# FFN activation quantisation: rounding offset moved from the transposed-tile evacuation into the down projection, with fp16 weights and immediate activation biases

A Trainium2 kernel in raw Bass, reviewed for correctness before it was run.

## The reference

~~~python
import numpy as np
import jax
import jax.numpy as jnp
def _softmax(x, axis=-1):
    return jax.nn.softmax(x, axis=axis)
def _gelu(x):
    return jax.nn.gelu(x, approximate=True)
def _silu(x):
    return jax.nn.silu(x)
def _sigmoid(x):
    return jax.nn.sigmoid(x)
def _layernorm(x, axis=-1, eps=1e-05):
    m = jnp.mean(x, axis=axis, keepdims=True)
    v = jnp.var(x, axis=axis, keepdims=True)
    return (x - m) / jnp.sqrt(v + eps)
def _scatter_add(tgt, idx, src, axis=0):
    return tgt.at[idx].add(src)
def _segment_sum(src, seg, n):
    return jax.ops.segment_sum(src, seg, n)
kernel_name = 'mk_decoder_preln_d1_seqx_r8_86ae63'
def setup_inputs(seed: int=0):
    np.random.seed(seed)
    _w = jnp.asarray
    def _rec_inputs():
        import jax
        import jax.numpy as jnp
        _rk = jax.random.key(seed)
        x = 7.22e-05 + 1 * jax.random.normal(jax.random.fold_in(_rk, 1), (32, 128, 128), jnp.float32)
        _lenS = 128 - jax.random.randint(jax.random.fold_in(_rk, 7), (32,), 0, max(1, 128 // 4) + 1, jnp.int32)
        _lenS2 = 128 - jax.random.randint(jax.random.fold_in(_rk, 8), (32,), 0, max(1, 128 // 4) + 1, jnp.int32)
        _ctx_1024P = jax.random.normal(jax.random.fold_in(_rk, 11), (32, 16, 128), jnp.float32)
        _ctx_1024c = jax.random.dirichlet(jax.random.fold_in(_rk, 511), 0.3 * jnp.ones((16,), jnp.float32), (32, 128))
        _ctx_1024t = jnp.einsum('bsk,bkd->bsd', _ctx_1024c, _ctx_1024P)
        _ctx_1024t = _ctx_1024t * jax.lax.rsqrt(jnp.mean(jnp.square(_ctx_1024t)) + 1e-12) * 0.953939
        ctx_1024 = 4.13588e-05 + 0.999923 * (_ctx_1024t + 0.3 * jax.random.normal(jax.random.fold_in(_rk, 611), (32, 128, 128), jnp.float32))
        _validS = jnp.arange(128)[None, :] < _lenS[:, None]
        _validS2 = jnp.arange(128)[None, :] < _lenS2[:, None]
        _causal = jnp.tril(jnp.ones((128, 128), dtype=bool))
        mask_BxSxS2_ik0 = jnp.where(jnp.broadcast_to(_validS2[:, None, :], (32, 128, 128)), 0, 1).astype(jnp.int32)
        return (x, ctx_1024, mask_BxSxS2_ik0)
    x, ctx_1024, mask_BxSxS2_ik0 = _rec_inputs()
    def _L0_attn_setup():
        import math
        import jax, jax.numpy as jnp
        import numpy as np
        LN_EPS = 1e-05
        def _relative_sinusoidal(t, hd, dtype):
            pos = jnp.arange(-(t - 1), t, dtype=dtype)[:, None]
            div = jnp.exp(jnp.arange(0, hd, 2, dtype=dtype) * (-math.log(10000.0) / hd))
            pe = jnp.zeros((2 * t - 1, hd), dtype=dtype)
            pe = pe.at[:, 0::2].set(jnp.sin(pos * div))
            pe = pe.at[:, 1::2].set(jnp.cos(pos * div))
            return pe
        key = jax.random.key(seed)
        ks = jax.random.split(key, 4)
        b, t, dim, H = (2, 256, 128, 16)
        hd = dim // H
        s = 0.02
        return {'x': jax.random.normal(ks[0], (b, t, dim), jnp.float32), 'ln_g': jnp.ones((dim,), jnp.float32), 'ln_b': jnp.zeros((dim,), jnp.float32), 'w_qkv': jax.random.normal(ks[1], (dim, 3 * dim), jnp.float32) * s, 'b_qkv': jnp.zeros((3 * dim,), jnp.float32), 'w_rel': jax.random.normal(ks[2], (hd, H), jnp.float32) * s, 'w_out': jax.random.normal(ks[3], (dim, dim), jnp.float32) * s, 'b_out': jnp.zeros((dim,), jnp.float32)}
    _L0_attn_all = _L0_attn_setup()
    _L0_attn_in = {k: v for k, v in _L0_attn_all.items() if k in ('ln_g', 'ln_b', 'w_qkv', 'b_qkv', 'w_rel', 'w_out', 'b_out')}
    del _L0_attn_all
    def _L0_xattn_setup():
        import jax, jax.numpy as jnp
        import numpy as np
        D_MODEL = 128
        NHEAD = 16
        HEAD_DIM = D_MODEL // NHEAD
        B, S = (4, 256)
        NEG_INF = -1000000000.0
        key = jax.random.key(seed)
        ks = jax.random.split(key, 12)
        s = 1.0 / np.sqrt(D_MODEL)
        inp = {'query': jax.random.normal(ks[0], (B, S, D_MODEL), jnp.float32), 'key': jax.random.normal(ks[1], (B, S, D_MODEL), jnp.float32), 'value': jax.random.normal(ks[2], (B, S, D_MODEL), jnp.float32), 'mask': jnp.broadcast_to(jnp.tril(jnp.ones((S, S), jnp.int32)), (B, S, S)), 'Wq': jax.random.normal(ks[3], (D_MODEL, D_MODEL), jnp.float32) * s, 'bq': jnp.zeros((D_MODEL,), jnp.float32), 'Wk': jax.random.normal(ks[4], (D_MODEL, D_MODEL), jnp.float32) * s, 'bk': jnp.zeros((D_MODEL,), jnp.float32), 'Wv': jax.random.normal(ks[5], (D_MODEL, D_MODEL), jnp.float32) * s, 'bv': jnp.zeros((D_MODEL,), jnp.float32), 'Wo': jax.random.normal(ks[6], (D_MODEL, D_MODEL), jnp.float32) * s, 'bo': jnp.zeros((D_MODEL,), jnp.float32)}
        return inp
    _L0_xattn_all = _L0_xattn_setup()
    _L0_xattn_in = {k: v for k, v in _L0_xattn_all.items() if k in ('Wq', 'bq', 'Wk', 'bk', 'Wv', 'bv', 'Wo', 'bo')}
    del _L0_xattn_all
    def _L0_ffn_setup():
        import jax, jax.numpy as jnp
        import numpy as np
        HIDDEN = 128
        INNER = 512
        def _weight_quant(w):
            scale = 1.0 / jnp.clip(jnp.mean(jnp.abs(w)), 1e-05)
            wq = jnp.clip(jnp.round(w * scale), -1.0, 1.0) / scale
            return w + jax.lax.stop_gradient(wq - w)
        def _act_quant(x):
            scale = 127.0 / jnp.clip(jnp.max(jnp.abs(x), axis=-1, keepdims=True), 1e-05)
            xq = jnp.clip(jnp.round(x * scale), -128.0, 127.0) / scale
            return x + jax.lax.stop_gradient(xq - x)
        def _bitlinear(x, w):
            return jnp.einsum('bsi,oi->bso', _act_quant(x), _weight_quant(w))
        key = jax.random.key(seed)
        k0, k1, k2, k3 = jax.random.split(key, 4)
        x = jax.random.normal(k0, (4, 256, HIDDEN), dtype=jnp.float32)
        w_gate = jax.random.normal(k1, (INNER, HIDDEN), dtype=jnp.float32) / np.sqrt(HIDDEN)
        w_up = jax.random.normal(k2, (INNER, HIDDEN), dtype=jnp.float32) / np.sqrt(HIDDEN)
        w_down = jax.random.normal(k3, (HIDDEN, INNER), dtype=jnp.float32) / np.sqrt(INNER)
        return {'x': x, 'w_gate': w_gate, 'w_up': w_up, 'w_down': w_down}
    _L0_ffn_all = _L0_ffn_setup()
    _L0_ffn_in = {k: v for k, v in _L0_ffn_all.items() if k in ('w_gate', 'w_up', 'w_down')}
    del _L0_ffn_all
    return {'x': x, 'ctx_1024': ctx_1024, 'mask_BxSxS2_ik0': mask_BxSxS2_ik0, 'L0_attn_ln_g': _L0_attn_in['ln_g'], 'L0_attn_ln_b': _L0_attn_in['ln_b'], 'L0_attn_w_qkv': _L0_attn_in['w_qkv'], 'L0_attn_b_qkv': _L0_attn_in['b_qkv'], 'L0_attn_w_rel': _L0_attn_in['w_rel'], 'L0_attn_w_out': _L0_attn_in['w_out'], 'L0_attn_b_out': _L0_attn_in['b_out'], 'L0_xattn_Wq': _L0_xattn_in['Wq'], 'L0_xattn_bq': _L0_xattn_in['bq'], 'L0_xattn_Wk': _L0_xattn_in['Wk'], 'L0_xattn_bk': _L0_xattn_in['bk'], 'L0_xattn_Wv': _L0_xattn_in['Wv'], 'L0_xattn_bv': _L0_xattn_in['bv'], 'L0_xattn_Wo': _L0_xattn_in['Wo'], 'L0_xattn_bo': _L0_xattn_in['bo'], 'L0_ffn_w_gate': _L0_ffn_in['w_gate'], 'L0_ffn_w_up': _L0_ffn_in['w_up'], 'L0_ffn_w_down': _L0_ffn_in['w_down']}
def reference(x, ctx_1024, mask_BxSxS2_ik0, L0_attn_ln_g, L0_attn_ln_b, L0_attn_w_qkv, L0_attn_b_qkv, L0_attn_w_rel, L0_attn_w_out, L0_attn_b_out, L0_xattn_Wq, L0_xattn_bq, L0_xattn_Wk, L0_xattn_bk, L0_xattn_Wv, L0_xattn_bv, L0_xattn_Wo, L0_xattn_bo, L0_ffn_w_gate, L0_ffn_w_up, L0_ffn_w_down):
    import jax
    import jax.numpy as jnp
    def _L0_attn_ref(x, ln_g, ln_b, w_qkv, b_qkv, w_rel, w_out, b_out):
        import math
        import jax, jax.numpy as jnp
        import numpy as np
        LN_EPS = 1e-05
        def _relative_sinusoidal(t, hd, dtype):
            pos = jnp.arange(-(t - 1), t, dtype=dtype)[:, None]
            div = jnp.exp(jnp.arange(0, hd, 2, dtype=dtype) * (-math.log(10000.0) / hd))
            pe = jnp.zeros((2 * t - 1, hd), dtype=dtype)
            pe = pe.at[:, 0::2].set(jnp.sin(pos * div))
            pe = pe.at[:, 1::2].set(jnp.cos(pos * div))
            return pe
        b, t, dim = x.shape
        hd, H = w_rel.shape
        scale = hd ** (-0.5)
        mu = jnp.mean(x, axis=-1, keepdims=True)
        var = jnp.mean(jnp.square(x - mu), axis=-1, keepdims=True)
        xn = (x - mu) * jax.lax.rsqrt(var + LN_EPS) * ln_g + ln_b
        qkv = (xn @ w_qkv + b_qkv).reshape(b, t, 3, H, hd)
        qkv = jnp.transpose(qkv, (2, 0, 3, 1, 4))
        q, k, v = (qkv[0], qkv[1], qkv[2])
        scores = jnp.einsum('bhqd,bhkd->bhqk', q, k) * scale
        rel_pe = _relative_sinusoidal(t, hd, scores.dtype)
        rel_bias = rel_pe @ w_rel
        idx = jnp.arange(t)[:, None] - jnp.arange(t)[None, :] + (t - 1)
        bias = jnp.transpose(rel_bias[idx], (2, 0, 1))[None]
        attn = jax.nn.softmax(scores + bias, axis=-1)
        out = jnp.einsum('bhqk,bhkd->bhqd', attn, v)
        out = jnp.transpose(out, (0, 2, 1, 3)).reshape(b, t, dim)
        return out @ w_out + b_out
    def _L0_xattn_ref(query, key, value, mask, Wq, bq, Wk, bk, Wv, bv, Wo, bo):
        import jax, jax.numpy as jnp
        import numpy as np
        D_MODEL = 128
        NHEAD = 16
        HEAD_DIM = D_MODEL // NHEAD
        B, S = (4, 256)
        NEG_INF = -1000000000.0
        b, sq, d = query.shape
        scale = np.float32(1.0 / np.sqrt(HEAD_DIM))
        def proj(x, W, bias):
            y = jnp.einsum('bsd,ed->bse', x, W) + bias
            return y.reshape(b, -1, NHEAD, HEAD_DIM).transpose(0, 2, 1, 3)
        q = proj(query, Wq, bq)
        k = proj(key, Wk, bk)
        v = proj(value, Wv, bv)
        scores = jnp.einsum('bhqd,bhkd->bhqk', q, k) * scale
        scores = jnp.where(mask[:, None, :, :] == 0, jnp.float32(NEG_INF), scores)
        attn = jax.nn.softmax(scores, axis=-1)
        out = jnp.einsum('bhqk,bhkd->bhqd', attn, v)
        out = out.transpose(0, 2, 1, 3).reshape(b, sq, d)
        return jnp.einsum('bsd,ed->bse', out, Wo) + bo
    def _L0_ffn_ref(x, w_gate, w_up, w_down):
        import jax, jax.numpy as jnp
        import numpy as np
        HIDDEN = 128
        INNER = 512
        def _weight_quant(w):
            scale = 1.0 / jnp.clip(jnp.mean(jnp.abs(w)), 1e-05)
            wq = jnp.clip(jnp.round(w * scale), -1.0, 1.0) / scale
            return w + jax.lax.stop_gradient(wq - w)
        def _act_quant(x):
            scale = 127.0 / jnp.clip(jnp.max(jnp.abs(x), axis=-1, keepdims=True), 1e-05)
            xq = jnp.clip(jnp.round(x * scale), -128.0, 127.0) / scale
            return x + jax.lax.stop_gradient(xq - x)
        def _bitlinear(x, w):
            return jnp.einsum('bsi,oi->bso', _act_quant(x), _weight_quant(w))
        gate = jax.nn.silu(_bitlinear(x, w_gate))
        up = _bitlinear(x, w_up)
        return _bitlinear(gate * up, w_down)
    x = x + _L0_attn_ref(_layernorm(x, axis=-1), L0_attn_ln_g, L0_attn_ln_b, L0_attn_w_qkv, L0_attn_b_qkv, L0_attn_w_rel, L0_attn_w_out, L0_attn_b_out)
    x = x + _L0_xattn_ref(_layernorm(x, axis=-1), ctx_1024, ctx_1024, mask_BxSxS2_ik0, L0_xattn_Wq, L0_xattn_bq, L0_xattn_Wk, L0_xattn_bk, L0_xattn_Wv, L0_xattn_bv, L0_xattn_Wo, L0_xattn_bo)
    x = x + _L0_ffn_ref(_layernorm(x, axis=-1), L0_ffn_w_gate, L0_ffn_w_up, L0_ffn_w_down)
    return x
_drawn_inputs = setup_inputs
def setup_inputs(seed=0):
    import zlib
    import numpy as np
    out = dict(_drawn_inputs(seed))
    spreads = {'L0_attn_ln_g': (1.0, 0.6),
     'L0_attn_ln_b': (0.0, 0.8),
     'L0_attn_b_qkv': (0.0, 0.367),
     'L0_attn_b_out': (0.0, 0.1),
     'L0_xattn_bq': (0.0, 0.306),
     'L0_xattn_bk': (0.0, 0.8),
     'L0_xattn_bv': (0.0, 0.1),
     'L0_xattn_bo': (0.0, 0.1)}
    factors = {'L0_attn_w_qkv': 7.91, 'L0_attn_w_rel': 8.0}
    for name, (base, spread) in spreads.items():
        noise = np.random.default_rng([zlib.crc32(name.encode()), seed]).standard_normal(out[name].shape)
        drawn = base * np.exp(spread * noise) if base else spread * noise
        out[name] = jnp.asarray(drawn.astype(out[name].dtype))
    for name, factor in factors.items():
        out[name] = (out[name] * factor).astype(out[name].dtype)
    return out
~~~

## The kernel before

This version passed the check below.

Parts that the change does not touch are left out, as marked.

~~~python
from contextlib import ExitStack
import numpy as np
import concourse.bass as bass
from concourse import mybir
F32 = mybir.dt.float32
BF16 = mybir.dt.bfloat16
F16 = mybir.dt.float16
I32 = mybir.dt.int32
ALU = mybir.AluOpType
ACT = mybir.ActivationFunctionType
AX = mybir.AxisListType
B, S, D, H, HD, F = 32, 128, 128, 16, 8, 512
CH = 4
HC = H // CH
PARTS = 3
QK_ROWS = PARTS * PARTS * HD
REL_PAIRS = ((0, 3), (1, 2), (2, 1))
REL_ROWS = sum(n for _, n in REL_PAIRS) * HD
A_ROWS = {"S": QK_ROWS + REL_ROWS, "X": QK_ROWS}
M_ROWS = 2
EPS = 1e-5
BIG = -1e30
ROUND32 = 1.5 * 2.0 ** 23
ROUND16 = 1536.0
STEPS = [(t, t) for t in range(-1, B + 10)]
CONST_COLS = 8
V_COPIES = 4
STACKS = 2
GROUP = 4
CTX_TURN, MASK_TURN, X_TURN = 0, 2, 1
ONES, IDENT, V_AUG_S, POOL_CONST = 2, 5, 14, 17
SCALED, QK_BIAS, REL_SPLIT, V_BIAS, DVE_CONST = 1, 6, 12, 15, 17
ABS_SUM, MEAN_W, FFN_CONST = 1, 2, 15
PE_SUMS, PE_CONST = 3, 5
X_FIRST = (0, 2, 8)
WARM, WARM_BATCHES = 4, 4
BIASED = (0, 1, 2, 3)
STACK_LOADS = 2 * len(REL_PAIRS) + 2
class Step:
    def __init__(self, s, x):
        self.first = {"S": s, "X": x, "F": x}
    def of(self, stage, lag):
        first = self.first[stage]
        return first - lag if first is not None and 0 <= first - lag < B else None
START = Step(0, None)
def layer(nc, x, ctx, mask, w_self, w_cross, w_ffn, w_down, cols, w_out_s, w_out_x, bo_rows,
          rel_w, rel_const, scratch, scratch_rel, out):
    es = ExitStack()
    with es:
        def sb(name, shape, dt=F32):
            return es.enter_context(nc.sbuf_tensor(name, shape, dt))
        def sem(name):
            return es.enter_context(nc.semaphore(name))
        x_all = sb("x_all", [S, B, D])
        w_qkv = {"S": sb("w_self_sb", [D, 3, D]), "X": sb("w_cross_sb", [D, 3, D])}
        w_o = {"S": sb("w_out_s_sb", [D, D]), "X": sb("w_out_x_sb", [D, D])}
        w_raw = sb("w_raw", [D, 3, F])
        w_tern = sb("w_tern", [D, 3, F], BF16)
        col = sb("col", [D, CONST_COLS])
        bo = sb("bo", [S, 2, D])
        shift = {"S": sb("shift_s", [S, D]), "X": sb("shift_x", [S, D])}
        qk_bias = {"S": sb("qk_bias_s", [D, 2]), "X": sb("qk_bias_x", [D, 2])}
        v_bias = sb("v_bias", [D, 2])
        v_bias_wide = sb("v_bias_wide", [D, 2, S])
        ident = sb("ident", [128, 128])
        ident_bf = sb("ident_bf", [128, 128], BF16)
        ident_h = sb("ident_h", [128, 128], F16)
        ones = sb("ones", [128, 128])
        first_act = sb("first_act", [128, 1])
        round16 = sb("round16", [128, 1])
        minus_round16 = sb("minus_round16", [128, 1])
        y_step2 = sb("y_step2", [S, 1])
        minus_half = sb("minus_half", [128, 1])
        abs_sum = sb("abs_sum", [D, 3])
        mean_w = sb("mean_w", [D, 3])
        inv_mean_w = sb("inv_mean_w", [D, 3])
        half_gate = sb("half_gate", [D, 1])
        half_gate_up = sb("half_gate_up", [D, 2])
        ones_bf = sb("ones_bf", [128, 128], BF16)
        relw = sb("relw", [D, 2])
        relc = sb("relc", [D, 3, S])
        rel_rest = sb("rel_rest", [D, 2, S])
        rel_parts = sb("rel_parts", [D, 2, PARTS, S], BF16)
        mask_in = sb("mask_in", [S, B, S], I32)
        ctxT = sb("ctxT", [D, B, S])
        stack_q = {a: sb(f"stack_q_{a}", [128, STACKS, H * S], BF16) for a in "SX"}
        stack_k = {a: sb(f"stack_k_{a}", [128, STACKS, H * S], BF16) for a in "SX"}
        v_aug = {a: sb(f"v_aug_{a}", [S, V_COPIES, H // 2, 4, 16]) for a in "SX"}
        mask_bias = sb("mask_bias", [S, 2, S], BF16)
# ... lines 90 to 100 left out
        neg_maxT = {a: sb(f"neg_maxT_{a}", [M_ROWS * H, S], BF16) for a in "SX"}
        probs = {a: sb(f"probs_{a}", [S, CH, HC * S]) for a in "SX"}
        o_raw = {a: sb(f"o_raw_{a}", [128, 2, S]) for a in "SX"}
        neg_mean = {k: sb(f"neg_mean_{k}", [S, 1]) for k in "SXF"}
        biased = sb("biased", [S, CH, HC, S], BF16)
        inv_sum = {a: sb(f"inv_sum_{a}", [S, H]) for a in "SX"}
        o_norm = {a: sb(f"o_norm_{a}", [S, H, HD]) for a in "SX"}
        oT = {a: sb(f"oT_{a}", [D, S]) for a in "SX"}
        amax_y = sb("amax_y", [S, 1])
        y_step = sb("y_step", [S, 1])
        y_inv = sb("y_inv", [S, 1])
        y_q = sb("y_q", [S, D], F16)
        yT = sb("yT", [D, S], BF16)
        gate_half = sb("gate_half", [S, 1])
        h_unit = sb("h_unit", [S, 1])
        tanh_g = sb("tanh_g", [S, F])
        h_gate = sb("h_gate", [S, F])
        h = sb("h", [S, F])
        amax_h = sb("amax_h", [S, 1])
        h_unit127 = sb("h_unit127", [S, 1])
        h_step = sb("h_step", [S, 1])
        h_inv = sb("h_inv", [S, 1])
        h_scale = sb("h_scale", [S, 1])
        down_scale = sb("down_scale", [S, 1])
        h_q = sb("h_q", [S, F], F16)
        hT = sb("hT", [128, CH, S], BF16)
        ps = [es.enter_context(nc.psum_tensor(f"bank{n}", [128, 512], F32)) for n in range(8)]
        bank_a, bank_b, bank_o = ps[0:2], ps[2:4], ps[4]
        bank_t, bank_s, bank_p = ps[5], ps[6], ps[7]
        def quarter(bank, n):
            return bank[:, n * 128:(n + 1) * 128]
        half_words = bank_s[:, 384:448]
        XNT_BANK = {"S": bank_s, "X": bank_o}
        names = (
            "rel_loaded qkv_loaded attn_loaded ffn_loaded x_loaded_first0 x_loaded_first1 x_loaded0 x_loaded1 ffn_const rel_out "
            "mask_loaded0 mask_loaded1 ctx_loaded0 ctx_loaded1 pool_const dve_const pe_const act_const stack_ready0 stack_ready1 "
            ""
            "neg_mean_S neg_mean_X neg_mean_F stats_S stats_X stats_F mv_S mv_X mv_F veps_S veps_X veps_F rstd_S rstd_X rstd_F xn_S "
            "xn_X xn_F shifted_S shifted_X xnT_ps_S xnT_ps_X xnT_S xnT_X qkv_ps_S qkv_ps_X q_S q_X "
            "k_S k_X v_S v_X part1_S part1_X rest_S rest_X part2_S part2_X part3_S part3_X parts_out_S "
            "parts_out_X parts_again_S parts_again_X stack_in_S0 stack_in_S1 stack_in_S2 stack_in_X0 stack_in_X1 stack_in_X2 mask_bias score_a_S score_a_X max_S "
            "max_X max_hi_S max_hi_X max_lo_S max_lo_X maxT_ps_S maxT_ps_X maxT_S maxT_X max_in_S0 max_in_S1 max_in_S2 "
            "max_in_X0 max_in_X1 max_in_X2 score_b_S score_b_X exp_S exp_X av_S av_X o_raw_S o_raw_X o_ps_S o_ps_X "
            "inv_sum_S inv_sum_X o_norm_S o_norm_X oT_ps_S oT_ps_X oT_S oT_X proj_S proj_X res_S res_X res_F "
            "amax_y y_step y_inv y_q yT_ps yT gate_half y_step2 h_unit gate_up tanh h_gate h amax_h h_unit127 "
            "h_step h_inv h_scale down_scale h_q hT_ps hT down out_stored ffn_sums"
        ).split()
        sems = {n: sem("s_" + n) for n in names}
        def first_head(c):
            return H // 2 * (c // 2) + c % 2
        def done(b, per=1, upto=None):
            return b * per + (per if upto is None else upto)
        def loaded(b, per):
            return (b // STACKS + 1) * per
        def in_group(b):
            return (b // GROUP // 2 + 1) * 16
        def after(eng, st, *users):
            for name, lag, *signal in users:
                stage = name[-1] if name[-2:] in ("_S", "_X") else "F"
                b = st.of(stage, lag)
                if b is not None:
                    eng.wait_ge(sems[name], done(b, CH, signal[0]) if signal else done(b))
                    return
        def run(step):
# ... lines 165 to 189 left out
        def _(sp):
# ... lines 191 to 197 left out
            sp.dma_start(scratch_rel.rearrange("o r t -> r o t"), rel_parts[:].rearrange("r o n t -> r (o n) t"))\
                .then_inc(sems["rel_out"], 16)
            sp.wait_ge(sems["pool_const"], ONES)
            for a in "SX":
                sp.dma_start(stack_k[a][A_ROWS[a]:A_ROWS[a] + M_ROWS, :, :].rearrange("r p (h t) -> r (p h) t", h=H),
# ... lines 203 to 224 left out
            def stack_in(a, st, lag):
# ... lines 226 to 230 left out
                if b >= STACKS:
                    sp.wait_ge(sems["score_b_" + a], done(b - STACKS, CH))
                parts = scratch[a][b % 2].rearrange("o (d h) t -> (o d) (h t)", d=HD)
                rows = PARTS * HD
# ... lines 235 to 241 left out
            def max_in(a, st, lag):
# ... lines 243 to 246 left out
                if b >= STACKS:
                    sp.wait_ge(sems["score_b_" + a], done(b - STACKS, CH))
                r = A_ROWS[a]
                sp.dma_start(stack_q[a][r:r + M_ROWS, b % STACKS, :], neg_maxT[a][:])\
# ... lines 251 to 292 left out
        def _(pool):
            n = 0
            def const(instruction):
                nonlocal n
                instruction.then_inc(sems["pool_const"], 1)
# ... lines 298 to 340 left out
            def normalise(k, st, lag):
# ... lines 342 to 350 left out
                pool.tensor_scalar(xn[k][:], x_all[:, b, :], neg_mean[k][:, 0:1], rstd[k][:, 0:1],
                                   ALU.add, ALU.mult).then_inc(sems["xn_" + k], 1)
            def quantise_y(st, lag):
                b = st.of("F", lag)
# ... lines 355 to 388 left out
            def max_hi(a, st, lag):
                b = st.of(a, lag)
                if b is None:
                    return
                pool.wait_ge(sems["max_" + a], done(b, CH))
                if b:
                    pool.wait_ge(sems["maxT_ps_" + a], done(b - 1))
# ... lines 396 to 403 left out
            def mask_to_bias(st, lag):
# ... lines 405 to 408 left out
                if b >= 2:
                    pool.wait_ge(sems["score_b_X"], done(b - 2, CH))
                    pool.wait_ge(sems["max_X"], done(b - 2, CH))
                pool.tensor_scalar(mask_bias[:, b % 2, :], mask_in[:, b, :],
                                   0.0, BIG, ALU.is_equal, ALU.mult).then_inc(sems["mask_bias"], 1)
            def gate_unit(st, lag):
# ... lines 415 to 417 left out
                if b == 0:
                    pool.wait_ge(sems["ffn_const"], FFN_CONST)
                pool.wait_ge(sems["y_step"], done(b))
                if b:
                    pool.wait_ge(sems["tanh"], done(b - 1))
                pool.tensor_tensor(gate_half[:], y_step[:], half_gate[:], ALU.mult).then_inc(sems["gate_half"], 1)
            def h_units(st, lag):
# ... lines 425 to 427 left out
                if b == 0:
                    pool.wait_ge(sems["ffn_const"], FFN_CONST)
                pool.wait_ge(sems["y_step"], done(b))
                if b:
                    pool.wait_ge(sems["h_scale"], done(b - 1))
                pool.tensor_tensor(y_step2[:], y_step[:], y_step[:], ALU.mult).then_inc(sems["y_step2"], 1)
                pool.wait_ge(sems["y_step2"], done(b))
# ... lines 435 to 453 left out
                normalise("X", st, 4)
                add_shift("S", st, 0)
                add_shift("X", st, 5)
                negate_mean("S", st, -1)
                inverse_std("S", st, -1)
                mask_to_bias(st, 5)
                variance("F", st, 7)
                negate_mean("F", st, 7)
                inverse_std("F", st, 7)
                rest("X", st, 4)
                max_hi("S", st, 2)
                normalise("F", st, 7)
            variance("S", START, 0)
            negate_mean("S", START, 0)
            inverse_std("S", START, 0)
            normalise("S", START, 0)
            identity(ident_bf)
            identity(ident_h)
            const(pool.memset(round16[:], ROUND16))
            const(pool.memset(minus_round16[:], -ROUND16))
            clear_values("S")
            assert n == V_AUG_S
            run(step)
        @block.scalar
        def _(act):
            def load(dst, src, name):
                act.dma_start(dst, src).then_inc(sems[name], 16)
            load(w_qkv["S"][:], w_self, "qkv_loaded")
            load(w_o["S"][:], w_out_s, "attn_loaded")
            load(w_o["X"][:], w_out_x, "attn_loaded")
            load(x_all[:, X_FIRST[1]:X_FIRST[2], :], xs[:, X_FIRST[1]:X_FIRST[2], :], "x_loaded_first1")
            load(bo[:], bo_rows, "attn_loaded")
            load(w_raw[:, 0:2, :], w_ffn, "ffn_loaded")
            load(w_raw[:, 2, :], w_down, "ffn_loaded")
            load(w_qkv["X"][:], w_cross, "attn_loaded")
            act.wait_ge(sems["pool_const"], ONES)
            act.activation(first_act[:], ones[:, 0:1], ACT.Exp).then_inc(sems["act_const"], 1)
            def exp(a, st, lag, c):
                b = st.of(a, lag)
                if b is None:
                    return
                act.wait_ge(sems["score_b_" + a], done(b, CH, c + 1))
                if b:
                    act.wait_ge(sems["av_" + a], done(b - 1, CH, c + 1))
                act.activation(probs[a][:, c, :], bank_b[c % 2][:, :], ACT.Exp).then_inc(sems["exp_" + a], 1)
            def copy(out_ap, in_ap):
                return act.activation(out_ap, in_ap, ACT.Copy)
            def o_raw_out(a, st, lag):
                b = st.of(a, lag)
                if b is None:
                    return
                act.wait_ge(sems["av_" + a], done(b, CH))
                if b:
                    act.wait_ge(sems["o_ps_" + a], done(b - 1))
                copy(o_raw[a][:].rearrange("p c s -> p (c s)"), bank_o[:, 0:256]).then_inc(sems["o_raw_" + a], 1)
            def xnT_out(a, st, lag):
                b = st.of(a, lag)
# ... lines 511 to 517 left out
            def qk_out(a, m, st, lag):
# ... lines 519 to 524 left out
                if a == "S" and b == 0:
                    act.wait_ge(sems["dve_const"], QK_BIAS)
                act.activation(qk[a][:, m, :], quarter(bank_p, m), ACT.Identity,
                               bias=qk_bias[a][:, m:m + 1], scale=(HD ** -0.5, 1.0)[m]).then_inc(sems[("q_", "k_")[m] + a], 1)
            def part1(a, st, lag):
                b = st.of(a, lag)
                if b is None:
                    return
                act.wait_ge(sems["k_" + a], done(b))
                if b >= 2:
                    act.wait_ge(sems["parts_out_" + a], done(b - 2, 16))
                    act.wait_ge(sems["parts_again_" + a], done(b - 2, 16))
                copy(qk_parts[a][:, b % 2, :, 0, :], qk[a][:]).then_inc(sems["part1_" + a], 1)
            def part2(a, st, lag):
                b = st.of(a, lag)
                if b is None:
                    return
                act.wait_ge(sems["rest_" + a], done(b))
                copy(qk_parts[a][:, b % 2, :, 1, :], qk_rest[a][:]).then_inc(sems["part2_" + a], 1)
            def hT_out(st, lag):
                b = st.of("F", lag)
                if b is None:
                    return
                act.wait_ge(sems["hT_ps"], done(b))
                if b:
                    act.wait_ge(sems["down"], done(b - 1))
                act.activation(hT[:].rearrange("p c s -> p (c s)"), bank_t[:, 0:256].bitcast(F16), ACT.Identity,
                               bias=minus_round16[:, 0:1]).then_inc(sems["hT"], 1)
            def v_out(a, st, lag):
                b = st.of(a, lag)
                if b is None:
                    return
                act.wait_ge(sems["qkv_ps_" + a], done(b))
                if b == 0:
                    act.wait_ge(sems["pool_const"], V_AUG_S if a == "S" else POOL_CONST)
                if b >= V_COPIES:
                    act.wait_ge(sems["av_" + a], done(b - V_COPIES, CH))
                copy(v_aug[a][:, b % V_COPIES, :, 0:4:3, 0:HD],
                     quarter(bank_p, 2).rearrange("s (j u d) -> s j u d", u=2, d=HD))\
                         .then_inc(sems["v_" + a], 1)
            def yT_out(st, lag):
                b = st.of("F", lag)
                if b is None:
                    return
                act.wait_ge(sems["yT_ps"], done(b))
                if b:
                    act.wait_ge(sems["gate_up"], done(b - 1))
                act.activation(yT[:], half_words.bitcast(F16), ACT.Identity, bias=minus_round16[:, 0:1])\
                    .then_inc(sems["yT"], 1)
            def maxT_out(a, st, lag):
                b = st.of(a, lag)
                if b is None:
                    return
                act.wait_ge(sems["maxT_ps_" + a], done(b))
                if b:
                    act.wait_ge(sems[f"max_in_{a}{(b - 1) % STACKS}"], loaded(b - 1, 16))
                copy(neg_maxT[a][:], half_words.bitcast(BF16)[0:M_ROWS * H, :]).then_inc(sems["maxT_" + a], 1)
            def oT_out(a, st, lag):
                b = st.of(a, lag)
                if b is None:
                    return
                act.wait_ge(sems["oT_ps_" + a], done(b))
                if b:
                    act.wait_ge(sems["proj_" + a], done(b - 1))
                copy(oT[a][:], quarter(bank_s, 1)).then_inc(sems["oT_" + a], 1)
            def tanh(st, lag):
                b = st.of("F", lag)
                if b is None:
                    return
                act.wait_ge(sems["gate_up"], done(b))
                act.wait_ge(sems["gate_half"], done(b))
                if b:
                    act.wait_ge(sems["h_gate"], done(b - 1))
                act.activation(tanh_g[:], bank_t[:, :], ACT.Tanh, scale=gate_half[:, 0:1])\
                    .then_inc(sems["tanh"], 1)
            def quantise_h(st, lag):
                b = st.of("F", lag)
                if b is None:
                    return
                act.wait_ge(sems["h_scale"], done(b))
                if b:
                    act.wait_ge(sems["hT_ps"], done(b - 1))
                act.activation(h_q[:], h[:], ACT.Identity, bias=round16[:, 0:1], scale=h_scale[:, 0:1])\
                    .then_inc(sems["h_q"], 1)
            def step(st):
                exp("X", st, 7, 2)
                exp("X", st, 7, 3)
                tanh(st, 8)
                o_raw_out("X", st, 7)
                exp("S", st, 3, 0)
                exp("S", st, 3, 1)
                maxT_out("X", st, 6)
                xnT_out("X", st, 4)
                exp("S", st, 3, 2)
                oT_out("X", st, 7)
                exp("S", st, 3, 3)
                qk_out("X", 0, st, 4)
                qk_out("X", 1, st, 4)
                quantise_h(st, 8)
                part1("X", st, 4)
                v_out("X", st, 4)
# ... lines 626 to 642 left out
        def _(dve):
            n = 0
            def const(instruction):
                nonlocal n
                instruction.then_inc(sems["dve_const"], 1)
                n += 1
                dve.wait_ge(sems["dve_const"], n)
            def ln_stats(k, st, lag):
# ... lines 651 to 659 left out
                else:
                    dve.wait_ge(sems["res_S" if k == "X" else "res_X"], done(b))
                if b:
                    dve.wait_ge(sems["mv_" + k], done(b - 1))
# ... lines 664 to 686 left out
            def rel_split(st, lag):
# ... lines 688 to 697 left out
                assert n == REL_SPLIT
                dve.wait_ge(sems["pool_const"], ONES)
                const(dve.tensor_copy(v_bias[:, 1:2], col[:, 7:8]))
                for m in range(2):
# ... lines 702 to 711 left out
            n_ffn = 0
            def ffn_const(instruction):
                nonlocal n_ffn
                instruction.then_inc(sems["ffn_const"], 1)
                n_ffn += 1
                dve.wait_ge(sems["ffn_const"], n_ffn)
            def weight_sums(st, lag):
                if st.of("S", lag) != 1:
                    return
                dve.wait_ge(sems["ffn_loaded"], 16 * 2)
                ffn_const(dve.tensor_reduce(abs_sum[:], w_raw[:], AX.X, ALU.add, apply_absolute_value=True))
                assert n_ffn == ABS_SUM
            def mean_weights(st, lag):
                if st.of("S", lag) != 2:
                    return
                dve.wait_ge(sems["ffn_sums"], 1)
                ffn_const(dve.tensor_scalar(mean_w[:], bank_t[:, 0:3], 1.0 / (D * F), 1e-5, ALU.mult, ALU.max))
                assert n_ffn == MEAN_W
                ffn_const(dve.reciprocal(inv_mean_w[:], mean_w[:]))
                ffn_const(dve.tensor_scalar(half_gate[:], mean_w[:, 0:1], 0.5, None, ALU.mult))
                ffn_const(dve.tensor_tensor(half_gate_up[:, 0:1], half_gate[:], mean_w[:, 1:2], ALU.mult))
                ffn_const(dve.tensor_scalar(half_gate_up[:, 1:2], half_gate_up[:, 0:1], 1.0 / 127.0, None,
                                            ALU.mult))
            def ternary_weights(st, lag):
                m = st.of("S", lag)
                if m is None or not 3 <= m < 6:
                    return
                m -= 3
                ffn_const(dve.tensor_scalar(w_raw[:, m, :], w_raw[:, m, :], inv_mean_w[:, m:m + 1], ROUND32,
                                            ALU.mult, ALU.add))
                ffn_const(dve.tensor_scalar(w_raw[:, m, :], w_raw[:, m, :], ROUND32, 1.0, ALU.subtract, ALU.min))
                ffn_const(dve.tensor_scalar(w_tern[:, m, :], w_raw[:, m, :], -1.0, None, ALU.max))
                assert m < 2 or n_ffn == FFN_CONST
            def row_max(a, st, lag, c):
                b = st.of(a, lag)
                if b is None:
                    return
                dve.wait_ge(sems["score_a_" + a], done(b, CH, c + 1))
                if c == 0 and b:
                    dve.wait_ge(sems["max_lo_" + a], done(b - 1))
                if a == "X" and c in BIASED:
                    if c == BIASED[0]:
                        dve.wait_ge(sems["mask_bias"], done(b))
                        if b:
                            dve.wait_ge(sems["max_X"], done(b - 1, CH))
                    for hh in range(HC):
                        head = first_head(c) + 2 * hh
                        last = dve.tensor_tensor_reduce(biased[:, c, hh, :], quarter(bank_a[c % 2], hh), mask_bias[:, b % 2, :],
                                                        -1.0, -2.0 * BIG, ALU.add, ALU.min,
                                                        neg_max[a][:, head:head + 1])
                    last.then_inc(sems["max_" + a], 1)
                    return
                dve.tensor_reduce(neg_max[a][:, first_head(c):first_head(c) + 2 * HC - 1:2],
                                  bank_a[c % 2][:, :].rearrange("i (h j) -> i h j", h=HC),
                                  AX.X, ALU.max, negate=True).then_inc(sems["max_" + a], 1)
            def attend_sums(a, st, lag):
                b = st.of(a, lag)
                if b is None:
                    return
                o = bank_t[:, 0:256].rearrange("s (h e) -> s h e", h=H)
                dve.wait_ge(sems["o_ps_" + a], done(b))
                dve.reciprocal(inv_sum[a][:], o[:, :, HD]).then_inc(sems["inv_sum_" + a], 1)
# ... lines 774 to 823 left out
            def gated(st, lag):
# ... lines 825 to 828 left out
                if b:
                    dve.wait_ge(sems["h_q"], done(b - 1))
                dve.tensor_tensor(h[:], h_gate[:], bank_p[:, :], ALU.mult).then_inc(sems["h"], 1)
            def h_max(st, lag):
# ... lines 833 to 861 left out
            def h_scaling(st, lag):
# ... lines 863 to 867 left out
                if b:
                    dve.wait_ge(sems["h_q"], done(b - 1))
                dve.tensor_tensor(h_scale[:], h_inv[:], h_unit[:], ALU.mult).then_inc(sems["h_scale"], 1)
            def residual_ffn(st, lag):
                b = st.of("F", lag)
# ... lines 873 to 876 left out
                dve.scalar_tensor_tensor(x_all[:, b, :], bank_t[:, 256:384], down_scale[:, 0:1], x_all[:, b, :],
                                         ALU.mult, ALU.add).then_inc(sems["res_F"], 1)
            def step(st):
                h_scaling(st, 9)
# ... lines 881 to 917 left out
        def _(pe):
            pe.wait_ge(sems["qkv_loaded"], 16 * 2)
            for m in range(3):
                pe.matmul(bank_o[:, m:m + 1], w_qkv["S"][:, m, :], col[:, 1:2], start=True, stop=True)\
                    .then_inc(sems["pe_const"], 1)
            pe.wait_ge(sems["pool_const"], IDENT)
            def shift_rows(st, lag):
                if st.of("S", lag) != 0:
# ... lines 926 to 931 left out
            def weight_sums(st, lag):
                if st.of("S", lag) != 1:
                    return
                pe.wait_ge(sems["dve_const"], DVE_CONST)
                pe.wait_ge(sems["ffn_const"], ABS_SUM)
                pe.matmul(bank_t[:, 0:3], ones[:], abs_sum[:], start=True, stop=True).then_inc(sems["ffn_sums"], 1)
            def head(c, hh):
                h = first_head(c) + 2 * hh
# ... lines 940 to 946 left out
            def scores_a(a, st, lag, c, *users):
# ... lines 948 to 963 left out
                for hh in range(HC):
                    last = pe.matmul(bank[:, part_of_bank(hh)], stack_q[a][rows, b % STACKS, head(c, hh)],
                                     stack_k[a][rows, b % STACKS, head(c, hh)], start=not masked,
                                     stop=not masked or hh == HC - 1)
                last.then_inc(sems["score_a_" + a], 1)
            def scores_b(a, st, lag, c, *users):
                b = st.of(a, lag)
# ... lines 971 to 982 left out
                for hh in range(HC):
                    last = pe.matmul(bank[:, part_of_bank(hh)], stack_k[a][rows, b % STACKS, head(c, hh)],
                                     stack_q[a][rows, b % STACKS, head(c, hh)], start=not masked,
                                     stop=not masked or hh == HC - 1)
                last.then_inc(sems["score_b_" + a], 1)
            def attend(a, st, lag, c, *users):
                b = st.of(a, lag)
                if b is None:
                    return
                pe.wait_ge(sems["exp_" + a], done(b, CH, c + 1))
                if c == 0:
                    if a == "S" and b == 0:
# ... lines 995 to 998 left out
                for hh in range(HC):
                    v = v_aug[a][:, b % V_COPIES, HC * half + hh, 2 * u:2 * u + 2, :].rearrange("s b e -> s (b e)")
                    last = pe.matmul(bank_o[32 * hh:32 * hh + 32, half * S:(half + 1) * S], v,
                                     probs[a][:, c, part_of_bank(hh)], start=u == 0, stop=u == 1,
                                     skip_group_check=True)
                last.then_inc(sems["av_" + a], 1)
            def o_transposed(a, st, lag, *users):
                b = st.of(a, lag)
                if b is None:
                    return
                if a == "S" and b == 0:
                    pe.wait_ge(sems["ffn_const"], MEAN_W)
                pe.wait_ge(sems["o_raw_" + a], done(b))
                after(pe, st, *users)
                for half in range(2):
                    last = pe.transpose(quarter(bank_t, half), o_raw[a][:, half, :], ident[:])
                last.then_inc(sems["o_ps_" + a], 1)
            def max_transposed(a, st, lag, *users):
                b = st.of(a, lag)
                if b is None:
                    return
                if b == 0:
                    pe.wait_ge(sems["pool_const"], V_AUG_S)
                pe.wait_ge(sems["max_lo_" + a], done(b))
                after(pe, st, *users)
# ... lines 1024 to 1059 left out
            def y_transposed(st, lag, *users):
# ... lines 1061 to 1064 left out
                after(pe, st, *users)
                pe.transpose(half_words.bitcast(F16), y_q[:], ident_h[:]).then_inc(sems["yT_ps"], 1)
            def project_out(a, st, lag, *users):
                b = st.of(a, lag)
# ... lines 1069 to 1071 left out
                after(pe, st, *users)
                pe.matmul(quarter(bank_s, 2), oT[a][:], w_o[a][:], start=True, stop=True)\
                    .then_inc(sems["proj_" + a], 1)
            def gate_up(st, lag, users_t, users_p):
# ... lines 1076 to 1078 left out
                if b == 0:
                    pe.wait_ge(sems["ffn_const"], FFN_CONST)
                pe.wait_ge(sems["yT"], done(b))
                after(pe, st, *users_t)
                after(pe, st, *users_p)
                pe.matmul(bank_t[:, :], yT[:], w_tern[:, 0, :], start=True, stop=True)
                pe.matmul(bank_p[:, :], yT[:], w_tern[:, 1, :], start=True, stop=True).then_inc(sems["gate_up"], 1)
            def h_transposed(st, lag, *users):
                b = st.of("F", lag)
                if b is None:
                    return
                pe.wait_ge(sems["h_q"], done(b))
                after(pe, st, *users)
                out16 = bank_t[:, 0:256].bitcast(F16)
                for c in range(CH):
                    last = pe.transpose(out16[:, c * 128:(c + 1) * 128], h_q[:, c * 128:(c + 1) * 128], ident_h[:])
                last.then_inc(sems["hT_ps"], 1)
            def down(st, lag, *users):
                b = st.of("F", lag)
                if b is None:
                    return
                pe.wait_ge(sems["hT"], done(b))
                after(pe, st, *users)
                for c in range(CH):
                    last = pe.matmul(bank_t[:, 256:384], hT[:, c, :], w_tern[:, 2, c * 128:(c + 1) * 128],
                                     start=c == 0, stop=c == CH - 1)
                last.then_inc(sems["down"], 1)
            def step(st):
                attend("S", st, 3, 1)
                attend("S", st, 3, 2)
                attend("S", st, 3, 3)
                xn_transposed("S", st, 0, ("res_X", 7), ("oT_X", 7), ("maxT_X", 6), ("res_S", 4), ("yT", 8), ("oT_S",
                              4), ("maxT_S", 3), ("xnT_S", 1))
                scores_a("S", st, 2, 3, ("max_S", 2, 2), ("max_X", 6, 4), ("max_X", 6, 2), ("max_S", 3, 4))
                h_transposed(st, 8, ("o_norm_X", 7), ("h_gate", 8), ("o_norm_S", 4), ("res_F", 9), ("hT", 9))
                scores_a("X", st, 5, 0, ("max_S", 2, 3), ("max_S", 2, 1), ("max_X", 6, 3), ("max_X", 6, 1))
                scores_b("X", st, 6, 0, ("exp_S", 3, 3), ("exp_S", 3, 1), ("exp_X", 7, 3), ("exp_X", 7, 1))
                down(st, 8)
                project_qkv("S", st, 0, ("v_X", 4), ("h", 8), ("v_S", 1))
                shift_rows(st, 0)
                weight_sums(st, 0)
                o_transposed("S", st, 3, ("res_F", 8), ("hT", 8), ("o_norm_X", 7), ("h_gate", 8), ("o_norm_S", 4))
                max_transposed("S", st, 2, ("xnT_S", 0), ("res_X", 7), ("oT_X", 7), ("maxT_X", 6), ("res_S", 4),
                               ("yT", 8), ("oT_S", 4), ("maxT_S", 3))
                scores_a("X", st, 5, 1, ("max_S", 2, 4), ("max_S", 2, 2), ("max_X", 6, 4), ("max_X", 6, 2))
                scores_a("X", st, 5, 2, ("max_X", 5, 1), ("max_S", 2, 3), ("max_S", 2, 1), ("max_X", 6, 3))
                scores_b("X", st, 6, 1, ("exp_S", 3, 4), ("exp_S", 3, 2), ("exp_X", 7, 4), ("exp_X", 7, 2))
                on_transposed("S", st, 3, ("maxT_S", 2), ("xnT_S", 0), ("res_X", 7), ("oT_X", 7), ("maxT_X", 6),
                              ("res_S", 4), ("yT", 8), ("oT_S", 4))
                attend("X", st, 6, 0, ("o_raw_S", 3), ("xnT_X", 4), ("o_raw_X", 7))
                y_transposed(st, 7, ("oT_S", 3), ("maxT_S", 2), ("xnT_S", 0), ("res_X", 7), ("oT_X", 7), ("maxT_X",
                             6), ("res_S", 4), ("yT", 8))
                scores_a("X", st, 5, 3, ("max_X", 5, 2), ("max_S", 2, 4), ("max_S", 2, 2), ("max_X", 6, 4))
                scores_b("X", st, 6, 2, ("exp_X", 6, 1), ("exp_S", 3, 3), ("exp_S", 3, 1), ("exp_X", 7, 3))
                scores_b("X", st, 6, 3, ("exp_X", 6, 2), ("exp_S", 3, 4), ("exp_S", 3, 2), ("exp_X", 7, 4))
                project_out("S", st, 3, ("yT", 7), ("oT_S", 3), ("maxT_S", 2), ("xnT_S", 0), ("res_X", 7), ("oT_X",
                            7), ("maxT_X", 6), ("res_S", 4))
                gate_up(st, 7, (("o_norm_S", 3), ("res_F", 8), ("hT", 8), ("o_norm_X", 7), ("h_gate", 8)), (("v_S",
# ... lines 1137 to 1157 left out
_OUT = ((B, S, D), "float32")
# ... lines 1159 to 1183 left out
def kernel(**inputs):
# ... lines 1185 to 1188 left out
    args = {k: nc.dram_tensor(k, v.shape, mybir.dt.from_np(v.dtype), kind="ExternalInput").ap()
            for k, v in arrays.items()}
    scratch = {a: [nc.dram_tensor(f"scratch_{a}{p}", (3 * PARTS - 1, D, S), BF16).ap() for p in range(2)]
               for a in "SX"}
    out = nc.dram_tensor("out", _OUT[0], F32, kind="ExternalOutput").ap()
    scratch_rel = nc.dram_tensor("scratch_rel", (2 * PARTS, D, S), BF16).ap()
# ... lines 1195 to 1198 left out
~~~

## The change

The quantised hidden tile keeps its +1536 rounding offset in fp16 through the PE transpose, so ScalarE can evacuate it as 256 packed fp32 words instead of 512 fp16 elements. The down projection uses fp16 ternary weights and removes the offset with a fifth accumulating matmul, -1536 times the per-partition sum of the four weight chunks. The other two rounding activations use Copy with an immediate bias. The two bias columns disappear and the constant counters are renumbered.

~~~diff
--- before.py
+++ after.py
@@ -27,11 +27,11 @@
 V_COPIES = 4
 STACKS = 2
 GROUP = 4
 CTX_TURN, MASK_TURN, X_TURN = 0, 2, 1
-ONES, IDENT, V_AUG_S, POOL_CONST = 2, 5, 14, 17
+ONES, IDENT, V_AUG_S, POOL_CONST = 2, 5, 13, 16
 SCALED, QK_BIAS, REL_SPLIT, V_BIAS, DVE_CONST = 1, 6, 12, 15, 17
-ABS_SUM, MEAN_W, FFN_CONST = 1, 2, 15
+ABS_SUM, MEAN_W, FFN_CONST = 1, 2, 17
 PE_SUMS, PE_CONST = 3, 5
 X_FIRST = (0, 2, 8)
 WARM, WARM_BATCHES = 4, 4
 BIASED = (0, 1, 2, 3)
@@ -54,9 +54,13 @@
         x_all = sb("x_all", [S, B, D])
         w_qkv = {"S": sb("w_self_sb", [D, 3, D]), "X": sb("w_cross_sb", [D, 3, D])}
         w_o = {"S": sb("w_out_s_sb", [D, D]), "X": sb("w_out_x_sb", [D, D])}
         w_raw = sb("w_raw", [D, 3, F])
-        w_tern = sb("w_tern", [D, 3, F], BF16)
+        w_tern = sb("w_tern", [D, 2, F], BF16)
+        w_down16 = sb("w_down16", [D, F], F16)
+        w_down_sum32 = sb("w_down_sum32", [128, D])
+        w_down_sum = sb("w_down_sum", [128, D], F16)
+        minus_offset = sb("minus_offset", [128, S], F16)
         col = sb("col", [D, CONST_COLS])
         bo = sb("bo", [S, 2, D])
         shift = {"S": sb("shift_s", [S, D]), "X": sb("shift_x", [S, D])}
         qk_bias = {"S": sb("qk_bias_s", [D, 2]), "X": sb("qk_bias_x", [D, 2])}
@@ -66,10 +70,8 @@
         ident_bf = sb("ident_bf", [128, 128], BF16)
         ident_h = sb("ident_h", [128, 128], F16)
         ones = sb("ones", [128, 128])
         first_act = sb("first_act", [128, 1])
-        round16 = sb("round16", [128, 1])
-        minus_round16 = sb("minus_round16", [128, 1])
         y_step2 = sb("y_step2", [S, 1])
         minus_half = sb("minus_half", [128, 1])
         abs_sum = sb("abs_sum", [D, 3])
         mean_w = sb("mean_w", [D, 3])
@@ -122,9 +124,9 @@
         h_inv = sb("h_inv", [S, 1])
         h_scale = sb("h_scale", [S, 1])
         down_scale = sb("down_scale", [S, 1])
         h_q = sb("h_q", [S, F], F16)
-        hT = sb("hT", [128, CH, S], BF16)
+        hT = sb("hT", [128, CH, S], F16)
         ps = [es.enter_context(nc.psum_tensor(f"bank{n}", [128, 512], F32)) for n in range(8)]
         bank_a, bank_b, bank_o = ps[0:2], ps[2:4], ps[4]
         bank_t, bank_s, bank_p = ps[5], ps[6], ps[7]
         def quarter(bank, n):
@@ -468,10 +470,9 @@
             inverse_std("S", START, 0)
             normalise("S", START, 0)
             identity(ident_bf)
             identity(ident_h)
-            const(pool.memset(round16[:], ROUND16))
-            const(pool.memset(minus_round16[:], -ROUND16))
+            const(pool.memset(minus_offset[:], -ROUND16))
             clear_values("S")
             assert n == V_AUG_S
             run(step)
         @block.scalar
@@ -547,10 +548,9 @@
                     return
                 act.wait_ge(sems["hT_ps"], done(b))
                 if b:
                     act.wait_ge(sems["down"], done(b - 1))
-                act.activation(hT[:].rearrange("p c s -> p (c s)"), bank_t[:, 0:256].bitcast(F16), ACT.Identity,
-                               bias=minus_round16[:, 0:1]).then_inc(sems["hT"], 1)
+                copy(hT[:].rearrange("p c s -> p (c s)").bitcast(F32), bank_t[:, 0:256]).then_inc(sems["hT"], 1)
             def v_out(a, st, lag):
                 b = st.of(a, lag)
                 if b is None:
                     return
@@ -568,9 +568,9 @@
                     return
                 act.wait_ge(sems["yT_ps"], done(b))
                 if b:
                     act.wait_ge(sems["gate_up"], done(b - 1))
-                act.activation(yT[:], half_words.bitcast(F16), ACT.Identity, bias=minus_round16[:, 0:1])\
+                act.activation(yT[:], half_words.bitcast(F16), ACT.Copy, bias=-ROUND16)\
                     .then_inc(sems["yT"], 1)
             def maxT_out(a, st, lag):
                 b = st.of(a, lag)
                 if b is None:
@@ -603,9 +603,9 @@
                     return
                 act.wait_ge(sems["h_scale"], done(b))
                 if b:
                     act.wait_ge(sems["hT_ps"], done(b - 1))
-                act.activation(h_q[:], h[:], ACT.Identity, bias=round16[:, 0:1], scale=h_scale[:, 0:1])\
+                act.activation(h_q[:], h[:], ACT.Copy, bias=ROUND16, scale=h_scale[:, 0:1])\
                     .then_inc(sems["h_q"], 1)
             def step(st):
                 exp("X", st, 7, 2)
                 exp("X", st, 7, 3)
@@ -739,9 +739,13 @@
                 m -= 3
                 ffn_const(dve.tensor_scalar(w_raw[:, m, :], w_raw[:, m, :], inv_mean_w[:, m:m + 1], ROUND32,
                                             ALU.mult, ALU.add))
                 ffn_const(dve.tensor_scalar(w_raw[:, m, :], w_raw[:, m, :], ROUND32, 1.0, ALU.subtract, ALU.min))
-                ffn_const(dve.tensor_scalar(w_tern[:, m, :], w_raw[:, m, :], -1.0, None, ALU.max))
+                ffn_const(dve.tensor_scalar(w_tern[:, m, :] if m < 2 else w_down16[:], w_raw[:, m, :], -1.0, None, ALU.max))
+                if m == 2:
+                    ffn_const(dve.tensor_reduce(w_down_sum32[:], w_down16[:].rearrange("p (c n) -> p n c", c=CH),
+                                                AX.X, ALU.add))
+                    ffn_const(dve.tensor_copy(w_down_sum[:], w_down_sum32[:]))
                 assert m < 2 or n_ffn == FFN_CONST
             def row_max(a, st, lag, c):
                 b = st.of(a, lag)
                 if b is None:
@@ -1099,10 +1103,11 @@
                     return
                 pe.wait_ge(sems["hT"], done(b))
                 after(pe, st, *users)
                 for c in range(CH):
-                    last = pe.matmul(bank_t[:, 256:384], hT[:, c, :], w_tern[:, 2, c * 128:(c + 1) * 128],
-                                     start=c == 0, stop=c == CH - 1)
+                    pe.matmul(bank_t[:, 256:384], hT[:, c, :], w_down16[:, c * 128:(c + 1) * 128],
+                              start=c == 0, stop=False)
+                last = pe.matmul(bank_t[:, 256:384], minus_offset[:], w_down_sum[:], start=False, stop=True)
                 last.then_inc(sems["down"], 1)
             def step(st):
                 attend("S", st, 3, 1)
                 attend("S", st, 3, 2)
~~~

## The check

The check is the build for the chip, then a run in the instruction-level simulator with its race detector on. The run must end, and the outputs must be finite and agree with the reference within bounds. The ways it can end:

A. it passes
B. a data race: two accesses to the same memory (SBUF, PSUM or DRAM) that nothing orders, a PSUM bank conflict among them
C. a semaphore race: a wait that different increments can meet, or an increment or clear that is not ordered with a wait and can change what the wait sees
D. deadlock or hang: instructions wait on each other for ever, whether the build finds the cycle, the simulator stops, or the run times out
E. NaN or inf turns up in an output or on the way
F. wrong values: finite, but they differ from the reference by more than the check allows
G. a read of memory that was never written or still holds another tile's data, or an access out of bounds
H. the build refuses the kernel: no space, an operand or instruction that the hardware rules do not allow, or a check of the builder such as low-precision accumulation
I. the chip stops the program with an error

## The review, before the run

**Packed copy in `hT_out`.** This is the most unusual line: `copy(hT[:]...bitcast(F32), bank_t[:, 0:256])`.
- The four transposes fill 4 × 128 fp16 slots, which is exactly 256 words, so no unwritten word is read.
- `h_q` holds 1536+q with |q| ≤ about 127, so its fp16 bits lie in about 0x6581 to 0x667F.
- Read as fp32, the high half gives an exponent field of 203 or 204. Every word is a finite normal near 2^76, never NaN, inf or subnormal.
- Copy with scale 1 and bias 0 returns such a word bit for bit, so both halves survive in order.
- `hT` is contiguous per partition: 512 fp16 become 256 fp32. Both offset and row length are even, so the widening bitcast is legal.

**Algebra.** `down` computes Σ_c Σ_p (1536+q)·w, then adds Σ_p (−1536)·`w_down_sum[p,n]`.
- The weight layout is `c*128+n`. The view `"p (c n) -> p n c"` puts c innermost, so `AX.X` reduces over chunks and leaves [128, 128], as needed.
- `minus_offset` is [K=128, M=S] and `w_down_sum` is [K=128, N=128], so the shapes match.
- Chunk sums lie in [−4, 4] and are exact in fp16. The reduction goes through fp32 `w_down_sum32`, so nothing accumulates in low precision.
- The largest partial sum is about 512 × 1663 = 851,456, below 2^24. fp32 PSUM stays exact and the result equals the old integer sum.

**PSUM group.** There are four matmuls with `start=c==0, stop=False`, then one with `start=False, stop=True`, all on `bank_t[:, 256:384]` and consecutive on PE. The first start clears bits over the bank, as before. Columns 0:256 were already evacuated, because `down` waits on `hT`. `down` is signalled by the fifth matmul, so `residual_ffn` cannot read an uncorrected sum. The reuse of `hT` behind `down` of b−1 also holds.

**ffn_const.** One for ABS_SUM, one for mean (2), four more (6), nine ternary operations (15) and two new ones (17). `FFN_CONST` is 17 and the assert runs after the additions. Each `ffn_const` waits for its own count, so the reduce sees a finished `w_down16` and the copy a finished sum. PE waits for 17 in `gate_up` at b = 0, before its first `down`. The additions sit in the same trip as the old final increment, so no new cycle of waits appears.

**pool_const.** Two memsets become one, so 14 and 17 become 13 and 16; `assert n == V_AUG_S` guards the first. `minus_offset` is written before `clear_values("S")`. PE waits for `V_AUG_S` in `max_transposed` at S lag 2, b = 0, and first uses `minus_offset` at lag 8. It is never rewritten.

**Immediate biases.** `yT_out` uses `ACT.Copy, bias=-ROUND16`; `quantise_h` adds `scale=h_scale[:, 0:1]`. The Trainium skill's "ScalarE: Activation LUTs" says scale and bias may each be an immediate or a per-partition pointer, so the mix is legal. The affine arithmetic is the one Identity performed, with the same output rounding. Neither activation needs a Pool constant now.

**Removed names.** In the shown code `round16` and `minus_round16` lose all three uses. `w_tern` with two slots is indexed only 0 and 1. A leftover use in an omitted line would fail the build, but the diff should have had to touch it.

**Space and dtypes.** The net growth is 1 KiB per partition. The visible tiles come to roughly 140–150 KiB, below about 208 KiB. Both operands of every down matmul are fp16.

**Least trust.** The Copy form with an immediate bias and a pointer scale, together with the widening bitcast, depends on the builder accepting them. The code already uses Copy widely and bitcasts in the narrowing direction.

Chances: A 89%, B 1%, C 1%, D 1%, E 1%, F 3%, G 1%, H 3%, I 0%.

Forecast: A

## The result

The version passed the check. It also gave the right result on a Trainium2 chip.

## Which parts matter

Each of these was run through the same check:

- the change without its part at lines 743 to 1104 (from `ffn_const(dve.tensor_scalar(w_tern[:, m, :], w_raw[:, m, :], -1.0, Non`) of the kernel before: was refused by the build ("IndexError: index 2 for dimension 1 is out of range [0, 2) for [128, 2, 512]. Note bass does not support negative indexing. /   line 916, in _: run(step) /   line 168, in run: step(Step(s, x))")

## Why

The pass rests on numbers that stay exact and on waits that already existed and now cover the new instructions.

**The widened evacuation.** `copy(hT[:].rearrange("p c s -> p (c s)").bitcast(F32), bank_t[:, 0:256])` moves two fp16 values per word.
- The four transposes in `h_transposed` write 512 fp16 slots, which are exactly those 256 words, so nothing unwritten is read.
- Each half holds 1536+q. For |q| ≤ 127 the fp16 bits run from 0x6581 to 0x667F, so the fp32 exponent field is 203 or 204. Every word is a normal number.
- With no offset in the data, q = 0 would be 0x0000 and negative values would set the sign bit. Some words would then be subnormal as fp32, and the argument would need another basis.

**The dtypes.** The packed copy converts nothing and the offset stays in `hT`, so `hT` had to become F16. A converting copy to bf16 would not serve either: bf16 has eight significant bits and would step by 8 between 1024 and 2048, which would destroy q. `w_down16` holds -1, 0 and 1, exact in fp16.

**The correction.** The fifth matmul adds -1536 times the chunk sum. The view `"p (c n) -> p n c"` sums over c, matching the slices `c * 128:(c + 1) * 128`. Chunk sums lie in [-4, 4]. The largest partial sum is about 512 × 1663 = 851,456, below 2^24, so fp32 accumulation is exact. Grouping the columns as `(n c)` in that view would yield finite wrong values.

**Order on `bank_t` and `hT`.** PE waits for `sems["hT"]` before `down` writes the bank that ScalarE was reading. The signal sits on the fifth matmul, so `residual_ffn` sees the corrected sum. Had it stayed on the fourth, DVE could have read during the last write. `hT_out` waits for `down` of b-1 before it overwrites `hT`.

**Counts.** DVE counts 1, 2, 6, 15 and then 17. `assert m < 2 or n_ffn == FFN_CONST` guards this, and `gate_up` waits for 17 at b = 0, one step lag before the first `down`. On Pool one memset is gone, so 14 and 17 became 13 and 16. `assert n == V_AUG_S` guards the first. A `POOL_CONST` left at 17 would leave `v_out` waiting for an increment that no longer comes, if no omitted line checks it.

**The run with a part left out.** Without lines 743 to 1104 the build stopped with "index 2 for dimension 1 is out of range [0, 2) for [128, 2, 512]". This shows that shrinking `w_tern` and moving the down weights belong together. It says nothing of the offset arithmetic or the waits. The slips named above are not run.

**What stays open.** No run isolates the widened copy or the two `ACT.Copy` forms with an immediate bias. The pass compares final outputs within bounds, so it does not prove that every copied word is bit-identical.

## On a chip

A simulator pass alone would leave open whether ScalarE's Copy returns each packed fp32 word bit for bit, and whether Copy with an immediate bias and a pointer scale acts the same on silicon. The reported Trainium2 run gave the right result, which settles the outcome within the comparison's bounds but not bit identity; nothing shown compares the words themselves.

## The review in hindsight

The forecast of A was right. Three steps decided it: the bit range 0x6581 to 0x667F with exponent field 203 or 204, the bound 851,456 < 2^24, and the count 1, 2, 6, 15, 17 set against the assert and the wait in `gate_up`.

One step claimed more than its support. "Copy with scale 1 and bias 0 returns such a word bit for bit" was stated as fact. The Trainium skill's "ScalarE: Activation LUTs" gives FP32 internal compute and lists a generation budget of 1 ULP for identity; it does not state that Copy is bit-exact. A one-ULP error in a packed word would move the low fp16 half by one quantisation step. A milder caution applies to "The affine arithmetic is the one Identity performed": the general formula supports it, but no line of the code does. The review did name the Copy form and the widening bitcast as deserving the least trust, but its doubt there was whether the builder would accept them, not whether the values would be exact.

## What to carry to other kernels

When data is moved under a wider dtype, work out which bit patterns the packed words can take and whether every one is a normal number in that dtype. When an offset is carried through a matmul and subtracted later, check that the storage dtype still resolves one step at the offset's size and that the largest partial sum stays below 2^24 in fp32. When constants are added or removed, recount each counter against every wait that names it, and put the completion signal on the last matmul of the lengthened group.
